# A change to a kernel

A Trainium2 kernel in raw Bass. Each change is traced through the code before it is run; then its result is given, and at the end why.

## The inputs

From the reference program:

~~~python
kernel_name = 'mk_conv_preact_d2_conv_nchw32_r2_8fecf5'
~~~

The reference program's inputs, by name, type and shape:

~~~text
x: float32 [8, 32, 192, 192]
L0_conv_w_off: float32 [64, 32, 3, 3]
L0_conv_b_off: float32 [64]
L0_conv_w_dcn: float32 [32, 32, 3, 3]
L0_conv_b_dcn: float32 [32]
L1_conv_w1: float32 [32, 64]
L1_conv_b1: float32 [64]
L1_conv_w2: float32 [64, 288]
L1_conv_b2: float32 [288]
~~~

## The kernel

This version passes the check below. Parts that the changes do not touch are left out, as marked.

~~~python
from contextlib import ExitStack
import numpy as np
import concourse.bass as bass
from concourse import mybir
F32 = mybir.dt.float32
BF16 = mybir.dt.bfloat16
U16 = mybir.dt.uint16
ALU = mybir.AluOpType
ACT = mybir.ActivationFunctionType
P = 128
C = 32
G = P // C
B, H, W = 8, 192, 192
HW = H * W
WP = W + 2
NB = 4
CHUNKS = H // (G * NB)
TOTAL = B * CHUNKS
HALF = NB // 2
N = NB * W
BLOCKS = H // G
HID = 64
EPS = 1e-5
CNT = HW // G
STILES = 8
SW = HW // G // STILES
XS, SS, YS, HS = 3, 3, 17, 4
ABOVE, MID, BELOW = 0, 1, 2
BANK = 512
Q = 2
CQ = C // Q
PAIRS = W // 2
PW = PAIRS + 2
OW = PAIRS + 1
DCN_STEP = 3
DW_STEP = 19
LAST = TOTAL - 1
TAIL = TOTAL - DW_STEP
TAPS = Q * 2 * 2 * 2
K_AVG, K_EYE, K_CEN = slice(0, P), slice(P, P + CQ), slice(P + CQ, P + CQ + TAPS)
K_SIGN = slice(P + CQ + TAPS, P + CQ + TAPS + 1)
K_ALL = P + CQ + TAPS + 1
# ... lines 43 to 50 stand in the diff
    return 3 + (n % CHUNKS in (0, CHUNKS - 1))
def s_dmas(n):
    return 2 + (n % CHUNKS % SS == 0) + 2 * (n % CHUNKS == CHUNKS - 1)
def r_dmas(n):
    return 1
def h_dmas(n):
    return 3 if n % CHUNKS == CHUNKS - 1 or n % YS == YS - 1 else 2
# ... lines 58 to 63 stand in the diff
    b, j = divmod(n, CHUNKS)
    return PADDED * b + (min(j, 2) + 1 if j < CHUNKS - 1 else PADDED)
def small_order():
    order = [("xm", 0), ("ob", 0)]
    for b in range(B + 1):
        if b:
            order += [("ym", b - 1), ("hid", b - 1), ("tap", b - 1), ("wb", b - 1)]
        if b + 1 < B:
# ... lines 72 to 78 stand in the diff
        def sem(name):
            return ctx.enter_context(nc.semaphore(name))
        xv = [sb(f"xv{s}", [P, 3, NB, WP]) for s in range(XS)]
        nb = [sb(f"nb{s}", [P, 3, NB, W]) for s in range(2)]
        du = [sb(f"du{s}", [P, NB, W]) for s in range(2)]
        dv = [sb(f"dv{s}", [P, NB, W]) for s in range(2)]
# ... lines 85 to 88 left out
        yr = sb("yr", [P, YS * NB, Q, PW])
        yh = sb("yh", [P, HS * NB, Q, PW])
        yf = sb("yf", [P, 2, Q, PW])
        ypad = [sb(f"ypad{s}", [P, Q, PW]) for s in range(2)]
        ot = [sb(f"ot{s}", [P, NB, Q, OW]) for s in range(2)]
        st = [sb(f"st{s}", [P, SW]) for s in range(2)]
# ... lines 95 to 108 left out
        w1r = sb("w1r", [P, Q, P])
        w2r = sb("w2r", [P, TAPS // 2, P])
        b2r = sb("b2r", [P, TAPS])
        b1c = sb("b1c", [P, 1])
# ... lines 113 to 115 left out
        zero = sb("zero", [P, 2 * WP])
        xs1 = sb("xs1", [P, STILES])
        xs2 = sb("xs2", [P, STILES])
        ys1 = [sb(f"ys1{s}", [P, Q, CHUNKS]) for s in range(2)]
        ys2 = [sb(f"ys2{s}", [P, CHUNKS]) for s in range(2)]
        xn = sb("xn", [P, 16])
        yn = sb("yn", [P, 16])
        half = sb("half", [P, 1])
        pv = sb("pv", [P, B])
        npiv = sb("npiv", [P, B])
        mx = [sb(f"mx{s}", [P, 1]) for s in range(2)]
        nmx = [sb(f"nmx{s}", [P, 1]) for s in range(2)]
        mvx = sb("mvx", [P, 2])
        rx = sb("rx", [P, 1])
        mvy = sb("mvy", [P, 2])
        ry = sb("ry", [P, 1])
        my_neg = sb("my_neg", [P, 1])
# ... lines 133 to 138 stand in the diff
        ob = [sb(f"ob{s}", [P, 2]) for s in range(2)]
        db = [sb(f"db{s}", [P, Q]) for s in range(2)]
        wb = sb("wb", [P, Q])
        z = ctx.enter_context(nc.psum_tensor("z", [P, 2, 2, BANK], F32))
        dc = ctx.enter_context(nc.psum_tensor("dc", [P, Q, BANK], F32))
        dw = ctx.enter_context(nc.psum_tensor("dw", [P, BANK], F32))
        sm = ctx.enter_context(nc.psum_tensor("sm", [P, BANK], F32))
# ... lines 146 to 148 left out
        cleared = sem("cleared")
        first_in = [sem(f"first_in{i}") for i in range(STILES)]
# ... lines 151 to 153 left out
        r_in = [sem(f"r_in{s}") for s in range(YS)]
        s_sh = [sem(f"s_sh{s}") for s in range(SS)]
        se_in = [sem(f"se_in{s}") for s in range(2)]
        y_sh = [sem(f"y_sh{s}") for s in range(HS)]
# ... lines 158 to 166 left out
        y_row = sem("y_row")
# ... lines 168 to 178 left out
        dcn_mm = sem("dcn_mm")
        y_done = sem("y_done")
        y_sq = sem("y_sq")
        dw_mm = sem("dw_mm")
        o_done = sem("o_done")
        small = sem("small")
        small_rd = sem("small_rd")
        x_tot = sem("x_tot")
        y_tot = sem("y_tot")
        x_step = sem("x_step")
        y_step = sem("y_step")
# ... lines 190 to 199 left out
        def wait(eng, s, value):
            if value > 0:
                eng.wait_ge(s, value)
# ... lines 203 to 206 left out
        def y_at(n):
            return n % YS * NB
# ... lines 209 to 218 left out
        def _(sp):
            def x_load(n):
                b, j = divmod(n, CHUNKS)
                k = j * NB
                wait(sp, x_free, n - XS + 1)
                v, done = xv[n % XS], x_in[n % XS]
                for view in range(3):
                    line, k0, k1 = P * k + C * (view - 1), 0, NB
                    if j == 0 and view == ABOVE:
                        sp.dma_start(v[C:P, view, 0, 1:W + 1], lines[b, 0:P - C, :]).then_inc(done, 16)
                        k0 = 1
                    if j == CHUNKS - 1 and view == BELOW:
                        sp.dma_start(v[0:P - C, view, NB - 1, 1:W + 1],
                                     lines[b, H * C - P + C:H * C, :]).then_inc(done, 16)
                        k1 = NB - 1
                    sp.dma_start(v[:, view, k0:k1, 1:W + 1],
                                 blocks_of(b, line + P * k0, k1 - k0)).then_inc(done, 16)
            def st_load(b, i):
                wait(sp, st_used, b * STILES + i - 1)
# ... lines 238 to 250 stand in the diff
                sp.wait_ge(sampled, n + 1)
                sp.wait_ge(s_pads, SS * b + min(j + 1, SS))
                wait(sp, dcn_mm, 2 * (n - 2))
                lo, hi = slice(0, P // 2), slice(P // 2, P)
                sp.dma_start(sh[lo, k:k + NB, :], sr[hi, k:k + NB, :]).then_inc(done, 16)
                if j == 0:
                    sp.dma_start(se[hi, b % 2, :], sr[lo, k, :]).then_inc(se_in[b % 2], 16)
                    sp.dma_start(fe[2 * C:3 * C, b % 2, :], sr[0:C, k, :]).then_inc(done, 16)
                    sp.dma_start(sh[hi, k:k + NB - 1, :], sr[lo, k + 1:k + NB, :]).then_inc(done, 16)
                elif k == 0:
                    sp.dma_start(sh[hi, SS * NB - 1, :], sr[lo, 0, :]).then_inc(done, 16)
                    sp.dma_start(sh[hi, 0:NB - 1, :], sr[lo, 1:NB, :]).then_inc(done, 16)
                else:
                    sp.dma_start(sh[hi, k - 1:k + NB - 1, :], sr[lo, k:k + NB, :]).then_inc(done, 16)
                if j == CHUNKS - 1:
                    sp.wait_ge(se_in[b % 2], 16 * (b // 2 + 1))
                    sp.dma_start(sh[hi, k + NB - 1, :], se[hi, b % 2, :]).then_inc(done, 16)
                    sp.dma_start(fe[C:2 * C, b % 2, :], sr[P - C:P, k + NB - 1, :]).then_inc(done, 16)
            def y_shift(n):
# ... lines 270 to 272 left out
                if j == 0:
                    sp.wait_ge(y_row, y_rows(b + 1))
                    wait(sp, e_in[b % 2], EDGES * 16 * (b // 2))
                    sp.dma_start(yf[hi, b % 2], yr[lo, k]).then_inc(f_in[b % 2], 16)
                if n != LAST:
                    wait(sp, dw_mm, Q * (n - HS + 1))
                sp.dma_start(to[lo], yr[hi, k:k + NB]).then_inc(done, 16)
                if j == CHUNKS - 1:
                    sp.wait_ge(f_in[b % 2], 16 * (b // 2 + 1))
                    sp.dma_start(to[hi, 0:NB - 1], yr[lo, k + 1:k + NB]).then_inc(done, 16)
                    sp.dma_start(to[hi, NB - 1], yf[hi, b % 2]).then_inc(done, 16)
                elif n % YS == YS - 1:
                    sp.dma_start(to[hi, 0:NB - 1], yr[lo, k + 1:k + NB]).then_inc(done, 16)
                    sp.dma_start(to[hi, NB - 1], yr[lo, 0]).then_inc(done, 16)
                else:
                    sp.dma_start(to[hi], yr[lo, k + 1:k + NB + 1]).then_inc(done, 16)
            def store(n):
                b, j = divmod(n, CHUNKS)
                sp.wait_ge(o_done, 2 * (n + 1))
                sp.dma_start(out[b, :, NB * j:NB * j + NB], ot[n % 2][:]).then_inc(o_out[n % 2], 16)
            sp.dma_start(pv[:], pivots).then_inc(pv_in, 16)
            for i in range(STILES):
                sp.dma_start(first_tile(yr, i), planes[0, i]).then_inc(first_in[i], 16)
            x_load(0)
            x_load(1)
            for i in range(TOTAL):
                b, o = divmod(i, CHUNKS)
                if 0 <= i - DW_STEP - 1:
                    store(i - DW_STEP - 1)
                for n in (i - DW_STEP + 1, i - DW_STEP + 2):
                    if 0 <= n < TOTAL and (n % CHUNKS == 0) == (n == i - DW_STEP + 1):
                        y_shift(n)
                if i:
# ... lines 306 to 323 stand in the diff
            store(TOTAL - CHUNKS - 3)
            y_shift(TOTAL - CHUNKS)
            y_shift(LAST)
            for n in range(TOTAL - CHUNKS + 1, LAST):
                y_shift(n)
                store(n - 3)
            for n in range(LAST - 3, TOTAL):
                store(n)
            for s in range(2):
                sp.wait_ge(o_out[s], 16 * TOTAL // 2)
        @block.tensor
        def _(pe):
            halves = (slice(0, 2 * C), slice(2 * C, P))
            def conv(acc, weights, whole, moved):
                for kx in range(3):
                    for m, view in zip(halves, (whole, moved)):
                        last = nc.tensor.matmul(acc[m], weights[:, kx, :], view[:, :, kx:kx + W],
                                                start=kx == 0, stop=kx == 2)
                return last
            def offsets(n, i):
                b, j = divmod(n, CHUNKS)
                v = xv[n % XS]
                if i == 0:
                    pe.wait_ge(x_in[n % XS], ring(n, XS, x_dmas))
# ... lines 348 to 350 left out
                wait(pe, z_read, 2 * (n - 1) + i + 1)
                for h in range(2):
                    k = slice(HALF * h, HALF * h + HALF)
                    last = conv(z[:, i, h, 0:HALF * W], wos[b % 2][:, i], v[:, ABOVE, k, :], v[:, BELOW, k, :])
                last.then_inc(off_mm, 1)
            def deform(n, q):
                b, j = divmod(n, CHUNKS)
                k = s_at(n)
                if q == 0:
                    if j == 0:
                        pe.wait_ge(wd_ok, b + 1)
                    pe.wait_ge(s_sh[n % SS], ring(n, SS, s_dmas))
                    if j < CHUNKS - 1:
                        pe.wait_ge(s_sh[(n + 1) % SS], ring(n + 1, SS, s_dmas))
# ... lines 365 to 367 left out
                wait(pe, y_done, Q * (n - 1) + q + 1)
                weights = wds[b % 2]
                whole, moved = sr[:, k:k + NB], sh[:, k:k + NB]
                for kx in range(3):
                    for r, view in enumerate((whole, moved)):
                        for h in range(2):
# ... lines 374 to 377 left out
                            last = nc.tensor.matmul(dc[m, q, 0:NB * PAIRS], weights[:, kx, q], view[:, :, cols],
                                                    start=first, stop=final)
                if j == CHUNKS - 1:
                    n3 = (NB - 1) * PAIRS
                    for kx in range(3):
                        for h in range(2):
                            m = slice(C * (2 + h), C * (2 + h) + C)
                            last = nc.tensor.matmul(dc[m, q, n3:n3 + PAIRS], wde[:, kx, q],
                                                    fe[:, b % 2, kx + h:kx + h + W - 1:2], start=False, stop=kx == 2)
                last.then_inc(dcn_mm, 1)
            def depthwise(n, q):
                b, j = divmod(n, CHUNKS)
                if q == 0:
                    if j == 0:
                        pe.wait_ge(wy_ok, b + 1)
                    if n == LAST:
                        pe.wait_ge(y_end, 16 * h_dmas(n))
                    else:
                        pe.wait_ge(y_sh[n % HS], ring(n, HS, h_dmas))
                    if j == CHUNKS - 1:
                        pe.wait_ge(e_in[b % 2], 16 * EDGES * (b // 2 + 1))
                if n < TAIL:
                    wait(pe, o_done, Q * n + q)
                elif n < TAIL + 2:
                    pe.wait_ge(z_read, 2 * LAST + n - TAIL + 1)
# ... lines 403 to 405 left out
                for t in range(2):
                    for m, view in zip(halves, (yr[:, k:k + NB, q], late(n)[:, :, q])):
                        last = nc.tensor.matmul(acc[m], wy[b % 2][:, q, t], view[:, :, t:t + OW],
                                                start=t == 0, stop=t == 1)
                last.then_inc(dw_mm, 1)
            def small_turn(what, b):
                wait(pe, small_rd, SMALL[what, b])
            def average(what, b, col, src):
                small_turn(what, b)
                nc.tensor.matmul(sm[:, col:col + src.shape[1]], kc[:, K_AVG], src, start=True, stop=True)\
                    .then_inc(small, 1)
            def x_mean(b):
                pe.wait_ge(x_tot, b + 1)
                average("xm", b, C_XM, xn[:, SUMS])
            def idle_products(count):
                for _ in range(count):
                    nc.tensor.matmul(z[:, 0, 0, 0:HALF * W], zero[:, 0:P], zero[:, 0:HALF * W], start=True, stop=True)
            def x_biases(b):
                pe.wait_ge(mr_ok, 2 * b + 1)
                small_turn("ob", b)
                mean = mr[b % 2][:]
                for i in range(2):
                    for m in halves:
                        nc.tensor.matmul(sm[m, C_OB + i:C_OB + i + 1], wo_sum[:, i], mean, start=True, stop=True)
                for q in range(Q):
                    for g in range(G):
                        last = nc.tensor.matmul(sm[C * g:C * g + C, C_DB + q:C_DB + q + 1], wd_sum[:, q], mean,
                                                start=True, stop=True)
                last.then_inc(small, 1)
            def y_means(b):
# ... lines 436 to 449 stand in the diff
                    last = nc.tensor.matmul(sm[:, C_TAP + t:C_TAP + TAPS:TAPS // 2], w2r[:, t, :], hid[:],
                                            start=True, stop=True)
                last.then_inc(small, 1)
            def y_bias(b):
                pe.wait_ge(wy_ok, b + 1)
                small_turn("wb", b)
                for q in range(Q):
                    for t in range(2):
                        for m in halves:
# ... lines 459 to 465 stand in the diff
            x_mean(0)
            idle_products(2)
            x_biases(0)
            for i in range(TOTAL):
                b, o = divmod(i, CHUNKS)
                c, d = i - DW_STEP, i - DCN_STEP
# ... lines 472 to 517 left out
        def _(act):
            def offset(n, i):
# ... lines 520 to 523 left out
                wait(act, sampled, n - 1)
# ... lines 525 to 537 left out
            def sides(n):
                s, v = n % 2, xv[n % XS]
                act.wait_ge(x_in[n % XS], ring(n, XS, x_dmas))
                act.wait_ge(pads, pads_set(n))
                wait(act, sampled, n - 1)
                nc.scalar.activation(nb[s][:, :, :, 1:W], v[:, :, :, 1:W], ACT.Copy)
                nc.scalar.activation(nb[s][:, :, :, 0:1], v[:, :, :, 2:3], ACT.Copy).then_inc(sided, 1)
            def mirror_row(n):
# ... lines 546 to 548 left out
                kw = dict(func=ACT.Identity, bias=half[q]) if top else dict(func=ACT.Copy)
                nc.scalar.activation(out=mv[n % 2][q, k, :], in_=zero[q, 0:W], **kw).then_inc(mirror, 1)
            def finish(n, h):
                act.wait_ge(dw_mm, 2 * n + h + 1)
                if h == 0:
                    wait(act, o_out[n % 2], 16 * (n // 2))
                nc.scalar.activation(ot[n % 2][:, :, h], dw_bank(n, h).rearrange("p (k w) -> p k w", w=OW),
                                     ACT.Identity, bias=wb[:, h:h + 1]).then_inc(o_done, 1)
            def x_sums(b, i):
                s = i % 2
                act.wait_ge(st_in[s], (b - 1) * (16 * STILES // 2) + 16 * (i // 2 + 1))
                nc.scalar.activation(st[s][:], st[s][:], ACT.Identity, bias=npiv[:, b:b + 1],
                                     accum_out=xs1[:, i:i + 1]).then_inc(centred, 1)
# ... lines 562 to 571 stand in the diff
                    .then_inc(y_sq, 1)
            def totals(first, second, to_first, to_second, signal):
                nc.scalar.activation(first, first, ACT.Identity, scale=1.0 / CNT, accum_out=to_first)
                nc.scalar.activation(second, second, ACT.Identity, scale=1.0 / CNT,
                                     accum_out=to_second).then_inc(signal, 1)
            def x_totals(b):
                act.wait_ge(st_used, (b + 1) * STILES)
                totals(xs1[:], xs2[:], xn[:, 0:1], xn[:, 1:2], x_tot)
            def y_totals(b):
                act.wait_ge(y_sq, (b + 1) * CHUNKS)
                sums = ys1[b % 2]
                nc.scalar.activation(yj[:, 0:Q], sums[:], ACT.Identity, scale=1.0 / CNT, accum_out=yn[:, 0:1])
                for q in range(Q):
                    nc.scalar.activation(yj[:, Q + q], sums[:, q], ACT.Identity, scale=Q / CNT,
                                         accum_out=ymq[:, q:q + 1])
                nc.scalar.activation(ys2[b % 2][:], ys2[b % 2][:], ACT.Identity, scale=1.0 / CNT,
                                     accum_out=yn[:, 1:2]).then_inc(y_tot, 1)
            def read(what, b, dst, src, func=ACT.Identity, **kw):
                act.wait_ge(small, SMALL[what, b] + 1)
                nc.scalar.activation(dst, src, func, **kw).then_inc(small_rd, 1)
            def hidden_read(b):
                act.wait_ge(small, SMALL["hid", b] + 1)
                for half_of, m in enumerate((slice(0, HID), slice(HID, P))):
                    last = nc.scalar.activation(hid[m, half_of:half_of + 1], sm[m, C_HID:C_HID + 1], ACT.Relu,
                                                bias=b1c[m], scale=1.0 / (2 * G))
                last.then_inc(small_rd, 1)
            def off_bias(b):
                act.wait_ge(small, SMALL["ob", b] + 1)
                nc.scalar.activation(ob[b % 2][:, 0:1], sm[:, C_OB:C_OB + 1], ACT.Identity, bias=bo[:, 0:1],
                                     scale=0.5)
                nc.scalar.activation(ob[b % 2][:, 1:2], sm[:, C_OB + 1:C_OB + 2], ACT.Identity,
                                     bias=bo[:, 1:2], scale=0.5)
                for q in range(Q):
                    last = nc.scalar.activation(db[b % 2][:, q:q + 1], sm[:, C_DB + q:C_DB + q + 1], ACT.Identity,
                                                bias=bd[:, q:q + 1])
                last.then_inc(small_rd, 1)
                act.wait_ge(small_rd, SMALL["ob", b] + 1)
            act.wait_ge(piv, 1)
            for i in range(STILES):
                act.wait_ge(first_in[i], 16)
                wait(act, st_used, i - 1)
                nc.scalar.activation(first_tile(yh, i % 2), first_tile(yr, i), ACT.Square, bias=npiv[:, 0:1],
                                     accum_out=xs2[:, i:i + 1]).then_inc(st_used, 1)
            act.wait_ge(first_sum, STILES)
            x_totals(0)
            act.wait_ge(loaded, LOADED)
            nc.scalar.activation(bo[:], bo[:], ACT.Copy, scale=0.5).then_inc(bo_half, 1)
            act.wait_ge(bo_half, 1)
            read("xm", 0, mvx[:], sm[:, C_XM:C_XM + 2])
            sides(0)
            off_bias(0)
# ... lines 623 to 628 stand in the diff
                        x_totals(b + 1)
                if b and o == 4:
                    read("ym", b - 1, mvy[:], sm[:, C_YM:C_YM + 2])
                if b and o == 5:
                    hidden_read(b - 1)
                if b and o == 6:
                    read("tap", b - 1, tapr[:], sm[:, C_TAP:C_TAP + TAPS])
                if b + 1 < B and o == 10:
                    read("xm", b + 1, mvx[:], sm[:, C_XM:C_XM + 2])
                if b and o == 0:
# ... lines 639 to 645 stand in the diff
                offset(i, 0)
                side(i, 0)
                size(i, 0)
                offset(i, 1)
                side(i, 1)
                size(i, 1)
                if c >= 0:
                    finish(c, 1)
                if e >= 0:
                    y_square(e)
                if b and o == 3:
                    y_totals(b - 1)
                if i + 1 < TOTAL:
                    sides(i + 1)
# ... lines 660 to 670 stand in the diff
            finish_both(TAIL + 3)
            read("ym", B - 1, mvy[:], sm[:, C_YM:C_YM + 2])
            finish_both(TAIL + 4)
            hidden_read(B - 1)
            finish_both(TAIL + 5)
# ... lines 676 to 682 stand in the diff
        @block.vector
        def _(dve):
            def select(n):
                b, j = divmod(n, CHUNKS)
                s, v, q = n % 2, xv[n % XS], nb[n % 2]
                at = n * LERPS
                dve.wait_ge(sided, n + 1)
                dve.wait_ge(prepped, 4 * n + 1)
                m3 = mu[s][:].bitcast(U16).unsqueeze(1).to_broadcast([P, 3, NB, W])
                nc.vector.copy_predicated(q[:, :, :, 1:W - 1], m3[:, :, :, 1:W - 1],
                                          v[:, :, :, 3:W + 1]).then_inc(lerp, 1)
                m1 = mv[s][:].bitcast(U16)
                dve.wait_ge(prepped, 4 * n + 3)
                if j in (0, CHUNKS - 1):
                    dve.wait_ge(mirror, 2 * b + 1 + (j > 0))
                dve.wait_ge(lerp, at + 1)
                nc.vector.copy_predicated(v[:, ABOVE, :, 1:W + 1], m1, v[:, BELOW, :, 1:W + 1]).then_inc(lerp, 1)
                nc.vector.copy_predicated(q[:, ABOVE], m1, q[:, BELOW]).then_inc(lerp, 1)
            def blend(n):
                s, v, q, k = n % 2, xv[n % XS], nb[n % 2], s_at(n)
                at = n * LERPS
                two, own = q[:, ABOVE:MID + 1], v[:, ABOVE:MID + 1, :, 1:W + 1]
                u2 = du[s][:].unsqueeze(1).to_broadcast([P, 2, NB, W])
                dve.wait_ge(lerp, at + 3)
                nc.vector.tensor_tensor(two, two, own, ALU.subtract).then_inc(lerp, 1)
                dve.wait_ge(lerp, at + 4)
                dve.wait_ge(prepped, 4 * n + 4)
                nc.vector.tensor_tensor(two, two, u2, ALU.mult).then_inc(lerp, 1)
                dve.wait_ge(lerp, at + 5)
                nc.vector.tensor_tensor(two, two, own, ALU.add).then_inc(x_free, 1)
                dve.wait_ge(x_free, n + 1)
                nc.vector.tensor_tensor(q[:, ABOVE], q[:, ABOVE], q[:, MID], ALU.subtract).then_inc(lerp, 1)
                dve.wait_ge(lerp, at + 6)
                nc.vector.tensor_tensor(q[:, ABOVE], q[:, ABOVE], dv[s][:], ALU.mult).then_inc(lerp, 1)
                wait(dve, dcn_mm, 2 * (n - 2))
                if n >= SS:
                    dve.wait_ge(s_sh[n % SS], ring(n - SS, SS, s_dmas))
# ... lines 720 to 739 stand in the diff
                wait(dve, first_sum, i)
                nc.vector.scalar_tensor_tensor(
                    out=st[0][:], in0=first_tile(yr, i), scalar=npiv[:, 0:1],
                    in1=zero[:, 0:1].to_broadcast([P, SW]), op0=ALU.add, op1=ALU.add,
                    accum_out=xs1[:, i:i + 1]).then_inc(first_sum, 1)
            dve.wait_ge(x_step, 2)
            top, v, m = slice(0, C), xv[0], mx[0]
            nc.vector.tensor_scalar(v[top, ABOVE, 0, 1:W + 1], zero[top, 0:W], m[top], None, ALU.add)\
                .then_inc(x_row, 1)
            dve.wait_ge(x_row, 1)
            for view in (ABOVE, BELOW):
                last = nc.vector.tensor_scalar(v[:, view, :, 0:WP:WP - 1],
                                               zero[:, 0:2 * NB].rearrange("p (k e) -> p k e", e=2), m[:], None,
                                               ALU.add)
            last.then_inc(pads, 1)
# ... lines 755 to 770 stand in the diff
            def x_norm(b):
                at = b * X_STEPS
                mean = mvx[:, 0:1]
                pool.wait_ge(small_rd, SMALL["xm", b] + 1)
                tt(mx[b % 2][:], mean, npiv[:, b:b + 1], ALU.subtract).then_inc(x_step, 1)
                tt(nmx[b % 2][:], npiv[:, b:b + 1], mean, ALU.subtract).then_inc(x_step, 1)
                tt(xn[:, M_SQ], mean, mean, ALU.mult).then_inc(x_step, 1)
                pool.wait_ge(x_step, at + 3)
                tt(xn[:, V_ALL], mvx[:, 1:2], xn[:, M_SQ], ALU.subtract).then_inc(x_step, 1)
                pool.wait_ge(x_step, at + 4)
# ... lines 781 to 787 stand in the diff
                if b >= 2:
                    pool.wait_ge(off_mm, 2 * CHUNKS * (b - 1))
                if b:
                    ts(wos[b % 2][:], wo[:], rx[:], None, ALU.mult).then_inc(wo_ok, 1)
                if b >= 2:
                    pool.wait_ge(dcn_mm, 2 * CHUNKS * (b - 1))
                ts(wds[b % 2][:], wd[:], rx[:], None, ALU.mult).then_inc(wd_ok, 1)
            def edge_weights(b):
                wait(pool, dcn_mm, Q * CHUNKS * b)
                pool.wait_ge(mr_ok, 2 * b + 2)
                ts(wde[:], wdc[:], rxs[:], None, ALU.mult).then_inc(we_ok, 1)
                pool.wait_ge(we_ok, b + 1)
            def set_pads(n):
                b, j = divmod(n, CHUNKS)
                v, m = xv[n % XS], mx[b % 2]
                wait(pool, off_mm, 2 * (n - XS + 1))
                if j in (0, CHUNKS - 1):
                    wait(pool, x_free, n - XS + 1)
                    if j > 0 and b + 1 < B:
                        pool.wait_ge(x_step, X_STEPS * (b + 2))
# ... lines 808 to 810 left out
                    ts(v[q, view, k, 1:W + 1], zero[q, 0:W], m[q], None, ALU.add).then_inc(x_row, 1)
# ... lines 812 to 815 left out
                for view in (ABOVE, BELOW):
                    last = ts(v[:, view, :, 0:WP:WP - 1],
                              zero[:, 0:2 * NB].rearrange("p (k e) -> p k e", e=2), m[:], None, ALU.add)
                last.then_inc(pads, 1)
            def set_s_pads(n):
                b = n // CHUNKS
                k = s_at(n)
                wait(pool, dcn_mm, 2 * (n - SS + 1))
                ts(sr[:, k:k + NB, 0:WP:WP - 1], zero[:, 0:2 * NB].rearrange("p (k e) -> p k e", e=2),
                   mx[b % 2][:], None, ALU.add).then_inc(s_pads, 1)
            def set_edges(b):
                if b >= 2:
                    pool.wait_ge(dcn_mm, Q * CHUNKS * (b - 1))
                pool.wait_ge(pads, pads_set(CHUNKS * b + 2))
                for at, q in enumerate((slice(0, C), slice(P - C, P))):
                    ts(fe[q, b % 2, :], zero[q, 0:WP], mx[b % 2][q], None, ALU.add).then_inc(h_pads, 1)
                    pool.wait_ge(h_pads, 2 * b + at + 1)
# ... lines 833 to 841 stand in the diff
                ts(yn[:, V_EPS], yn[:, V_ALL], EPS, None, ALU.add).then_inc(y_step, 1)
                pool.wait_ge(y_step, at + 4)
                tt(ry[:], yn[:, V_EPS], half[:], ALU.pow).then_inc(y_step, 1)
# ... lines 845 to 851 stand in the diff
                if y_at(last) < y_at(first):
                    runs = [(y_at(first), YS * NB), (0, y_at(last) + NB)]
# ... lines 854 to 862 stand in the diff
                k, to = y_at(n) + NB - 1, late(n)
                pool.wait_ge(y_row, y_rows(b + 1))
                if n == LAST:
                    pool.wait_ge(y_end, 16 * h_dmas(n))
                else:
                    pool.wait_ge(y_sh[n % HS], ring(n, HS, h_dmas))
                for p0 in (P - 3 * CQ, P - CQ):
                    pool.dma_start(yr[p0:p0 + CQ, k], ypad[b % 2][p0:p0 + CQ]).then_inc(e_in[b % 2], 16)
                for p0 in (0, C):
                    pool.dma_start(to[p0:p0 + CQ, NB - 1], ypad[b % 2][p0:p0 + CQ]).then_inc(e_in[b % 2], 16)
            def y_weights(b):
# ... lines 874 to 897 stand in the diff
            pool.wait_ge(w_sums, 2)
            tt(wo_sum[:], wo_sum[:], wo[:, :, 2], ALU.add).then_inc(w_sums, 1)
            tt(wd_sum[:], wd_sum[:], wd[:, 2], ALU.add).then_inc(w_sums, 1)
            pool.wait_ge(w_sums, 4)
            x_norm(0)
            x_weights(0)
# ... lines 904 to 909 stand in the diff
                    set_pads(i + 2)
                if o == 0:
                    set_edges(b)
# ... lines 913 to 919 stand in the diff
                    set_y_pads(b - 1)
                if b >= 2 and o == 5:
                    set_y_edges(b - 2)
                if b and o == 6:
                    y_weights(b - 1)
                if o == 6:
                    edge_weights(b)
                if b + 1 < B and o == 10:
                    x_norm(b + 1)
                if o == 10:
                    set_pads(i + 1)
                if b + 1 < B and o == 11:
# ... lines 932 to 937 stand in the diff
            y_weights(B - 1)
            set_y_edges(B - 1)
def finish_out(got):
    got = np.asarray(got).reshape(B, 2, 2, 2, CQ, BLOCKS, Q, OW)
    image = np.empty((B, CQ, Q, BLOCKS, 2, 2, PAIRS, 2), got.dtype)
    for h in range(2):
        image[..., h] = got[:, :, 1 - h, ..., h:h + PAIRS].transpose(0, 3, 5, 4, 1, 2, 6)
    return np.roll(image.reshape(B, C, H, W), 2, axis=2)
def kernel(x, L0_conv_w_off, L0_conv_b_off, L0_conv_w_dcn, L0_conv_b_dcn, L1_conv_w1, L1_conv_b1,
# ... lines 947 to 949 left out
    p = np.arange(P)
    pc = p % CQ
    pr, ph, po = p // (2 * C), p // C % 2, p // CQ % 2
    order = np.arange(C).reshape(CQ, Q).T.reshape(C)
    consts = np.zeros((P, K_ALL), np.float32)
# ... lines 955 to 957 left out
    asc = np.ascontiguousarray
# ... lines 959 to 965 left out
    w2 = np.zeros((2, HID, TAPS // 2, P), chan_w2.dtype)
    b2 = np.zeros((P, TAPS), chan_b2.dtype)
    for at, (q, t, h, o) in enumerate(np.ndindex(Q, 2, 2, 2)):
        ky, kx = 2 * pr + po - o, 2 * t + ph - h
        on = (ky >= 0) & (ky <= 2) & (kx >= 0) & (kx <= 2)
        c = Q * pc + q
        w2[q, :, at % (TAPS // 2), on] = chan_w2[:, c[on], ky[on], kx[on]].T
        b2[on, at] = chan_b2[c[on], ky[on], kx[on]]
        consts[:, P + CQ + at] = (ky == 1) & (kx == 1)
    xc = asc(np.asarray(x)[:, order])
    w_dcn = bands(asc(L0_conv_w_dcn)[order][:, order].transpose(2, 1, 3, 0))
    w_edge = np.zeros((G, C, 3, Q, 2, CQ), np.float32)
    by_row = w_dcn.reshape(G, C, 3, 2, Q, CQ)
    w_edge[2, ..., 0, :] = w_edge[3, ..., 0, :] = by_row[2, ..., 0, :, :]
    w_edge[1, ..., 1, :] = w_edge[0, ..., 1, :] = by_row[1, ..., 1, :, :]
    rows = np.roll(np.asarray(x), -1, axis=2).reshape(B, CQ, Q, CHUNKS, NB, 2, 2, PAIRS, 2)
    xr = np.zeros((B, CHUNKS, 2, 2, 2, CQ, NB, Q, PW), np.float32)
    xr[..., 1:PAIRS + 1] = rows.transpose(0, 3, 5, 8, 6, 1, 4, 2, 7)
    arrays = {
        "x": asc(xc.transpose(0, 2, 1, 3)),
        "planes": asc(xc.reshape(B, C, G, STILES, SW).transpose(0, 3, 2, 1, 4)).reshape(B, STILES, P, SW),
        "w_off": bands(asc(L0_conv_w_off).reshape(C, 2, C, 3, 3)[order][:, :, order].transpose(3, 2, 1, 4, 0)),
        "b_off": asc(np.tile(asc(L0_conv_b_off).reshape(C, 2)[order], (G, 1))),
        "w_dcn": asc(w_dcn.reshape(P, 3, 2, Q, CQ).transpose(0, 1, 3, 2, 4)).reshape(P, 3, Q, C),
        "b_dcn": asc(asc(L0_conv_b_dcn).reshape(CQ, Q)[pc]),
        "w1": asc(np.tile(asc(L1_conv_w1).reshape(CQ, Q, HID)[pc], (1, 1, 2))),
        "b1": asc(np.tile(asc(L1_conv_b1), 2)).reshape(P, 1),
        "w2": w2.reshape(P, TAPS // 2, P),
        "b2": b2,
        "consts": consts,
# ... lines 996 to 1001 stand in the diff
    args = [nc.dram_tensor(name, a.shape, mybir.dt.from_np(a.dtype), kind="ExternalInput").ap()
            for name, a in maps.items()]
    out = nc.dram_tensor("out", (B, P, BLOCKS, Q, OW), F32, kind="ExternalOutput").ap()
    block_kernel(nc, *args, out)
    got = run_bass_kernel_spmd(nc, [maps], core_ids=[0]).results[0]["out"]
    return finish_out(got)
~~~

## The check

Each version is built for the chip and then run in the instruction-level simulator with its race detector on. The run must end, and the outputs must be finite and agree with the reference within bounds. A version can fail by a data race, a semaphore race, a deadlock, NaN or inf, wrong values, a read of memory that it has not written, or a refusal by the build. The simulator fills memory that was never written with NaN and refuses most reads of bytes that still belong to an earlier tile.

## Change 1, to the kernel above

~~~diff
--- before.py
+++ after.py
@@ -43,8 +43,8 @@
 SUMS, M_REL, M_SQ, V_ALL, V_EPS = slice(0, 2), *(slice(i, i + 1) for i in range(2, 6))
 C_XM, C_OB, C_DB, C_YM, C_HID, C_TAP, C_WB = 0, 2, 4, 6, 8, 9, 9 + TAPS
 BANDS = [(g, o) for o in range(2) for g in range(G) if 0 <= g - o <= 2]
-LOADED, LOADED_LATE = 16 * 6, 16 * 4
-X_STEPS, Y_STEPS = 6, 10
+LOADED, LOADED_LATE = 16 * 6, 16 * 5
+X_STEPS, Y_STEPS = 7, 11
 LERPS = 7
 PADDED = 4
 def x_dmas(n):
@@ -58,6 +58,7 @@
 def ring(n, slots, dmas):
     return 16 * sum(dmas(m) for m in range(n % slots, n + 1, slots))
 EDGES = 4
+STAGED = STILES * SW // (Q * PW)
 def y_rows(b):
     return sum(2 + (CHUNKS * m % YS > (CHUNKS * m + CHUNKS - 1) % YS) for m in range(b))
 def pads_set(n):
@@ -72,7 +73,7 @@
             order += [("xm", b + 1), ("ob", b + 1)]
     return {key: i for i, key in enumerate(order)}
 SMALL = small_order()
-def block_kernel(nc, x, planes, w_off, b_off, w_dcn, b_dcn, w1, b1, w2, b2, consts, xr, w_edge, pivots, out):
+def block_kernel(nc, x, planes, w_off, b_off, w_dcn, b_dcn, w1, b1, w2, b2, consts, xr, w_edge, pivots, w1x, out):
     with ExitStack() as ctx:
         def sb(name, shape, dt=F32):
             return ctx.enter_context(nc.sbuf_tensor(name, shape, dt))
@@ -133,6 +134,10 @@
         yj = sb("yj", [P, 2 * Q, CHUNKS])
         ymq = sb("ymq", [P, Q])
         pooled = sb("pooled", [P, Q])
+        pooled_x = sb("pooled_x", [P, 1])
+        xdev = [sb(f"xdev{s}", [P, 1]) for s in range(2)]
+        my = sb("my", [P, 1])
+        w1xr = sb("w1xr", [P, P])
         hid = sb("hid", [P, 2])
         tapr = sb("tapr", [P, TAPS])
         tap = sb("tap", [P, TAPS])
@@ -238,13 +243,6 @@
                 if b == 1 and i == 0:
                     sp.wait_ge(first_sum, STILES)
                 sp.dma_start(st[i % 2][:], planes[b, i]).then_inc(st_in[i % 2], 16)
-            def residual(n):
-                b, j = divmod(n, CHUNKS)
-                k = y_at(n)
-                wait(sp, dw_mm, Q * (n - YS + 1))
-                if n >= YS:
-                    sp.wait_ge(y_sh[(n - YS) % HS], ring(n - YS, HS, h_dmas))
-                sp.dma_start(yr[:, k:k + NB], xr[b, j]).then_inc(r_in[n % YS], 16)
             def s_shift(n):
                 b, j = divmod(n, CHUNKS)
                 k, done = s_at(n), s_sh[n % SS]
@@ -306,18 +304,13 @@
                     s_shift(i - 1)
                 if i + 2 < TOTAL:
                     x_load(i + 2)
-                if 0 <= i - DCN_STEP:
-                    residual(i - DCN_STEP)
                 if b + 1 < B and o < STILES:
                     st_load(b + 1, o)
             y_shift(TAIL + 2)
-            residual(LAST - 2)
             store(TAIL - 1)
-            residual(LAST - 1)
             y_shift(TAIL + 3)
             store(TAIL)
             s_shift(LAST)
-            residual(LAST)
             for n in range(TAIL + 4, TOTAL - CHUNKS):
                 y_shift(n)
                 store(n - 3)
@@ -436,14 +429,14 @@
                 pe.wait_ge(y_tot, b + 1)
                 average("ym", b, C_YM, yn[:, 0:2])
             def hidden(b):
-                pe.wait_ge(y_step, Y_STEPS * b + 7)
+                pe.wait_ge(y_step, Y_STEPS * b + 8)
                 if b == 0:
                     pe.wait_ge(loaded_late, LOADED_LATE)
                 small_turn("hid", b)
                 for q in range(Q):
-                    last = nc.tensor.matmul(sm[:, C_HID:C_HID + 1], w1r[:, q], pooled[:, q:q + 1],
-                                            start=q == 0, stop=q == Q - 1)
-                last.then_inc(small, 1)
+                    nc.tensor.matmul(sm[:, C_HID:C_HID + 1], w1r[:, q], pooled[:, q:q + 1], start=q == 0, stop=False)
+                nc.tensor.matmul(sm[:, C_HID:C_HID + 1], w1xr[:], pooled_x[:], start=False, stop=True)\
+                    .then_inc(small, 1)
             def taps(b):
                 small_turn("tap", b)
                 for t in range(TAPS // 2):
@@ -459,7 +452,7 @@
                             last = nc.tensor.matmul(sm[m, C_WB + q:C_WB + q + 1], wy[b % 2][:, q, t], my_neg[:],
                                                     start=t == 0, stop=t == 1)
                 last.then_inc(small, 1)
-            pe.wait_ge(cleared, 3)
+            pe.wait_ge(cleared, 4)
             pe.wait_ge(first_in[STILES - 3], 16)
             idle_products(4)
             pe.wait_ge(loaded, LOADED)
@@ -562,10 +555,22 @@
                 act.wait_ge(centred, (b - 1) * STILES + i + 1)
                 nc.scalar.activation(st[s][:], st[s][:], ACT.Square,
                                      accum_out=xs2[:, i:i + 1]).then_inc(st_used, 1)
+            def evacuate(n):
+                b, j = divmod(n, CHUNKS)
+                k = y_at(n)
+                wait(act, dw_mm, Q * (n - YS + 1))
+                if n >= YS:
+                    act.wait_ge(y_sh[(n - YS) % HS], ring(n - YS, HS, h_dmas))
+                for q in range(Q):
+                    act.wait_ge(dcn_mm, Q * n + q + 1)
+                    nc.scalar.activation(yr[:, k:k + NB, q, 1:PAIRS + 1],
+                                         dc[:, q, 0:NB * PAIRS].rearrange("p (k w) -> p k w", w=PAIRS),
+                                         ACT.Identity, bias=db[b % 2][:, q:q + 1],
+                                         accum_out=ys1[b % 2][:, q, j:j + 1]).then_inc(y_done, 1)
             def y_square(n):
                 b, j = divmod(n, CHUNKS)
                 k = y_at(n)
-                act.wait_ge(y_done, Q * (n + 1))
+                act.wait_ge(r_in[n % YS], ring(n, YS, r_dmas))
                 wait(act, y_sq, n)
                 nc.scalar.activation(junk[:].rearrange("p (k q w) -> p k q w", q=Q, w=PAIRS),
                                      yr[:, k:k + NB, :, 1:PAIRS + 1], ACT.Square, bias=nmx[b % 2][:], accum_out=ys2[b % 2][:, j:j + 1])\
@@ -623,6 +628,8 @@
             for i in range(TOTAL):
                 b, o = divmod(i, CHUNKS)
                 c, e = i - DW_STEP, i - DCN_STEP - 1
+                if e >= 0:
+                    evacuate(e)
                 if b + 1 < B and 1 < o <= STILES + 1:
                     x_sums(b + 1, o - 2)
                     if o == STILES + 1:
@@ -639,7 +646,7 @@
                     off_bias(b)
                 if b and o == 7:
                     wait(act, o_done, Q * CHUNKS * (b - 1))
-                    read("wb", b - 1, wb[:], sm[:, C_WB:C_WB + Q], bias=mvy[:, 0:1])
+                    read("wb", b - 1, wb[:], sm[:, C_WB:C_WB + Q], bias=my[:])
                     act.wait_ge(small_rd, SMALL["wb", b - 1] + 1)
                 if c >= 0:
                     finish(c, 0)
@@ -660,11 +667,15 @@
             def finish_both(n):
                 for q in range(Q):
                     finish(n, q)
+            evacuate(LAST - 3)
+            finish_both(TAIL)
             y_square(LAST - 3)
-            finish_both(TAIL)
+            evacuate(LAST - 2)
+            finish_both(TAIL + 1)
             y_square(LAST - 2)
-            finish_both(TAIL + 1)
             finish_both(TAIL + 2)
+            evacuate(LAST - 1)
+            evacuate(LAST)
             y_square(LAST - 1)
             y_square(LAST)
             y_totals(B - 1)
@@ -676,7 +687,7 @@
             read("tap", B - 1, tapr[:], sm[:, C_TAP:C_TAP + TAPS])
             finish_both(TAIL + 6)
             act.wait_ge(o_done, Q * CHUNKS * (B - 1))
-            read("wb", B - 1, wb[:], sm[:, C_WB:C_WB + Q], bias=mvy[:, 0:1])
+            read("wb", B - 1, wb[:], sm[:, C_WB:C_WB + Q], bias=my[:])
             act.wait_ge(small_rd, SMALL["wb", B - 1] + 1)
             for n in range(TOTAL - CHUNKS, TOTAL):
                 finish_both(n)
@@ -720,20 +731,7 @@
                 dve.wait_ge(lerp, at + 7)
                 nc.vector.tensor_tensor(sr[:, k:k + NB, 1:W + 1], q[:, ABOVE], q[:, MID], ALU.add)\
                     .then_inc(sampled, 1)
-            def evacuate(n):
-                b, j = divmod(n, CHUNKS)
-                k = y_at(n)
-                dve.wait_ge(r_in[n % YS], ring(n, YS, r_dmas))
-                if j == 0:
-                    dve.wait_ge(small_rd, SMALL["ob", b] + 1)
-                for q in range(Q):
-                    y = yr[:, k:k + NB, q, 1:PAIRS + 1]
-                    dve.wait_ge(dcn_mm, Q * n + q + 1)
-                    nc.vector.scalar_tensor_tensor(
-                        out=y, in0=dc[:, q, 0:NB * PAIRS].rearrange("p (k w) -> p k w", w=PAIRS),
-                        scalar=db[b % 2][:, q:q + 1], in1=y, op0=ALU.add, op1=ALU.add,
-                        accum_out=ys1[b % 2][:, q, j:j + 1]).then_inc(y_done, 1)
-            dve.wait_ge(cleared, 3)
+            dve.wait_ge(cleared, 4)
             dve.wait_ge(piv, 1)
             for i in range(STILES):
                 dve.wait_ge(first_in[i], 16)
@@ -755,16 +753,9 @@
             dve.wait_ge(loaded, LOADED)
             dve.wait_ge(x_step, X_STEPS)
             nc.vector.tensor_scalar(wos[0][:], wo[:], rx[:], None, ALU.mult).then_inc(wo_ok, 1)
-            for i in range(TOTAL - 1):
+            for i in range(TOTAL):
                 select(i)
                 blend(i)
-                if 0 <= i - DCN_STEP:
-                    evacuate(i - DCN_STEP)
-            select(LAST)
-            evacuate(LAST - 3)
-            blend(LAST)
-            for n in range(LAST - 2, TOTAL):
-                evacuate(n)
         @block.gpsimd
         def _(pool):
             ts, tt = nc.gpsimd.tensor_scalar, nc.gpsimd.tensor_tensor
@@ -781,7 +772,8 @@
                 ts(xn[:, V_EPS], xn[:, V_ALL], EPS, None, ALU.add).then_inc(x_step, 1)
                 pool.wait_ge(x_step, at + 5)
                 tt(rx[:], xn[:, V_EPS], half[:], ALU.pow).then_inc(x_step, 1)
-                pool.wait_ge(x_step, at + 6)
+                tt(xdev[b % 2][:], xn[:, 0:1], mean, ALU.subtract).then_inc(x_step, 1)
+                pool.wait_ge(x_step, at + 7)
             def x_weights(b):
                 tt(mr[b % 2][:], nmx[b % 2][:], rx[:], ALU.mult).then_inc(mr_ok, 1)
                 tt(rxs[:], kc[:, K_SIGN], rx[:], ALU.mult).then_inc(mr_ok, 1)
@@ -833,9 +825,8 @@
             def y_norm(b):
                 at = b * Y_STEPS
                 pool.wait_ge(small_rd, SMALL["ym", b] + 1)
-                tt(yn[:, M_REL], mvy[:, 0:1], nmx[b % 2][:], ALU.add).then_inc(y_step, 1)
-                pool.wait_ge(y_step, at + 1)
-                tt(yn[:, M_SQ], yn[:, M_REL], yn[:, M_REL], ALU.mult).then_inc(y_step, 1)
+                tt(my[:], mvy[:, 0:1], mx[b % 2][:], ALU.add).then_inc(y_step, 1)
+                tt(yn[:, M_SQ], mvy[:, 0:1], mvy[:, 0:1], ALU.mult).then_inc(y_step, 1)
                 pool.wait_ge(y_step, at + 2)
                 tt(yn[:, V_ALL], mvy[:, 1:2], yn[:, M_SQ], ALU.subtract).then_inc(y_step, 1)
                 pool.wait_ge(y_step, at + 3)
@@ -845,7 +836,8 @@
                 tt(pooled[:], ymq[:], mvy[:, 0:1].to_broadcast([P, Q]), ALU.subtract).then_inc(y_step, 1)
                 pool.wait_ge(y_step, at + 6)
                 ts(pooled[:], pooled[:], ry[:], None, ALU.mult).then_inc(y_step, 1)
-                ts(my_neg[:], mvy[:, 0:1], -1.0, None, ALU.mult)
+                ts(pooled_x[:], xdev[b % 2][:], ry[:], float(Q), ALU.mult, ALU.mult).then_inc(y_step, 1)
+                ts(my_neg[:], my[:], -1.0, None, ALU.mult)
             def set_y_pads(b):
                 first, last = CHUNKS * b, CHUNKS * b + CHUNKS - 1
                 runs = [(y_at(first), y_at(last) + NB)]
@@ -854,9 +846,9 @@
                 for k0, k1 in runs:
                     ts(yr[:, k0:k1, :, 0:PW:PW - 1].rearrange("p k q e -> p (k q) e"),
                        zero[:, 0:2 * Q * (k1 - k0)].rearrange("p (k e) -> p k e", e=2),
-                       mvy[:, 0:1], None, ALU.add).then_inc(y_row, 1)
+                       my[:], None, ALU.add).then_inc(y_row, 1)
                 wait(pool, e_in[b % 2], 16 * EDGES * (b // 2))
-                ts(ypad[b % 2][:].rearrange("p q w -> p (q w)"), zero[:, 0:Q * PW], mvy[:, 0:1], None,
+                ts(ypad[b % 2][:].rearrange("p q w -> p (q w)"), zero[:, 0:Q * PW], my[:], None,
                    ALU.add).then_inc(y_row, 1)
             def set_y_edges(b):
                 n = CHUNKS * b + CHUNKS - 1
@@ -874,24 +866,30 @@
                 at = b * Y_STEPS
                 pool.wait_ge(small_rd, SMALL["tap", b] + 1)
                 tt(tap[:], tapr[:], b2r[:], ALU.add).then_inc(y_step, 1)
-                pool.wait_ge(y_step, at + 8)
+                pool.wait_ge(y_step, at + 9)
                 ts(tap[:], tap[:], ry[:], None, ALU.mult).then_inc(y_step, 1)
-                pool.wait_ge(y_step, at + 9)
+                pool.wait_ge(y_step, at + 10)
                 tt(tap[:], tap[:], kc[:, K_CEN], ALU.add).then_inc(y_step, 1)
-                pool.wait_ge(y_step, at + 10)
+                pool.wait_ge(y_step, at + 11)
                 if b >= 2:
                     pool.wait_ge(dw_mm, 2 * CHUNKS * (b - 1))
                 tt(wy[b % 2][:].rearrange("p q t (s c) -> p (q t s) c", c=CQ),
                    kc[:, K_EYE].unsqueeze(1).to_broadcast([P, TAPS, CQ]),
                    tap[:].unsqueeze(2).to_broadcast([P, TAPS, CQ]), ALU.mult).then_inc(wy_ok, 1)
+            def add_residual(n):
+                b, j = divmod(n, CHUNKS)
+                k = y_at(n)
+                pool.wait_ge(y_done, Q * (n + 1))
+                pool.dma_start(yr[:, k:k + NB], xr[b, j], accum_op=ALU.add).then_inc(r_in[n % YS], 16)
             nc.gpsimd.memset(zero[:], 0.0).then_inc(cleared, 1)
             nc.gpsimd.memset(half[:], -0.5).then_inc(cleared, 1)
             nc.gpsimd.memset(hid[:], 0.0).then_inc(cleared, 1)
+            nc.gpsimd.memset(yr[:, STAGED:, :, 0:PW:PW - 1].rearrange("p k q e -> p (k q) e"), 0.0).then_inc(cleared, 1)
             for t, a in ((kc, consts), (wo, w_off), (bo, b_off), (wd, w_dcn), (bd, b_dcn), (wdc, w_edge)):
                 pool.dma_start(t[:], a).then_inc(loaded, 16)
             pool.wait_ge(pv_in, 16)
             ts(npiv[:], pv[:], -1.0, None, ALU.mult).then_inc(piv, 1)
-            pool.wait_ge(cleared, 3)
+            pool.wait_ge(cleared, 4)
             pool.wait_ge(loaded, LOADED)
             tt(wo_sum[:], wo[:, :, 0], wo[:, :, 1], ALU.add).then_inc(w_sums, 1)
             tt(wd_sum[:], wd[:, 0], wd[:, 1], ALU.add).then_inc(w_sums, 1)
@@ -904,6 +902,8 @@
             pool.wait_ge(pads, 1)
             for i in range(TOTAL):
                 b, o = divmod(i, CHUNKS)
+                if i > DCN_STEP:
+                    add_residual(i - DCN_STEP - 1)
                 if o == 0:
                     if b == 0:
                         set_pads(i + 1)
@@ -913,7 +913,7 @@
                 if o < SS:
                     set_s_pads(i)
                 if i == 0:
-                    for t, a in ((w1r, w1), (b1c, b1), (w2r, w2), (b2r, b2)):
+                    for t, a in ((w1r, w1), (w1xr, w1x), (b1c, b1), (w2r, w2), (b2r, b2)):
                         pool.dma_start(t[:], a).then_inc(loaded_late, 16)
                 if b and o == 4:
                     y_norm(b - 1)
@@ -932,6 +932,8 @@
                     set_pads(i + 1)
                     x_weights(b + 1)
                     set_pads(i + 2)
+            for n in range(LAST - DCN_STEP, TOTAL):
+                add_residual(n)
             set_y_edges(B - 2)
             y_norm(B - 1)
             set_y_pads(B - 1)
@@ -996,6 +998,7 @@
         "xr": xr.reshape(B, CHUNKS, P, NB, Q, PW),
         "w_edge": w_edge.reshape(P, 3, Q, C),
         "pivots": asc(np.tile(np.asarray(x)[:, ::Q, 0, 0].T, (P // CQ, 1))),
+        "w1x": asc(np.tile(asc(L1_conv_w1).reshape(CQ, Q, HID)[pc, po], (1, 2))),
     }
     nc = bacc.Bacc("TRN2", target_bir_lowering=False, num_devices=1)
     maps = {f"in_{name}": a for name, a in arrays.items()}
~~~

### Trace

1. The hunks, in order:
   - Constants: LOADED_LATE 5×16, X_STEPS 7, Y_STEPS 11, new STAGED; new argument w1x.
   - New SBUF tensors pooled_x, xdev, my, w1xr.
   - SP: `residual` and its calls go (yr, r_in).
   - PE: hidden waits for Y_STEPS·b+8 and gains a w1xr product into sm; `cleared` becomes 4.
   - ACT: gains evacuate (dc to yr, ys1, y_done); y_square waits on r_in; wb bias becomes my.
   - ACT tail: reordered.
   - DVE: evacuate goes; its loop becomes select and blend.
   - Pool: x_norm gains xdev; y_norm and pads use my, and y_weights is renumbered.
   - Pool: add_residual, an accumulating DMA of xr into yr, r_in; a fourth memset on yr pads; w1x load.
   - Host: array w1x.

2. Sizes. CHUNKS = 192/16 = 12, TOTAL = 96, PAIRS = 96, PW = 98, Q·PW = 196. yr has 17·4 = 68 rows, so 13328 elements per partition. SW = 36864/4/8 = 1152. STILES·SW = 9216. Growth in SBUF is about 130 floats per partition, which is small.

3. Constants. Late loads are w1r, w1xr, b1c, w2r, b2r: five, matching 16·5. x_step: mx, nmx, M_SQ, V_ALL, V_EPS, rx, xdev make 7. y_step: my 1, M_SQ 2, V_ALL 3, V_EPS 4, ry 5, pooled 6, pooled scaled 7, pooled_x 8, tap 9, 10, 11. Hidden's +8 and the waits at+9, at+10, at+11 agree. `cleared` gets four increments, and PE, DVE and Pool wait for 4.

4. hidden: is the chain a single accumulation group? q=0 starts, q=1 continues, w1xr stops; all write sm column C_HID on 128 partitions. w1xr is [P,P], and w1x is [pc, po] of (16,2,64), giving (128,64), tiled to (128,128). loaded_late at 80 covers it for b=0. Closed.

5. xdev: `tt(xdev[b % 2][:], xn[:, 0:1], mean, ...)`. xn[:,0:1] comes from x_totals(b), ordered through x_tot, the average and small_rd. Its next write is x_totals(b+1), later on ACT than off_bias(b), which needs x_biases(b) and so mr_ok, issued behind `pool.wait_ge(x_step, at + 7)`. Closed.

6. my: written at the head of y_norm; `pool.wait_ge(y_step, at + 2)` covers that increment and M_SQ before pooled, my_neg and pads run. ACT reads it for wb after small, which follows wy_ok. The next y_norm waits for small_rd of "ym" of the next image, which follows that wb read in ACT's order. Closed.

7. evacuate on ACT. The bias db is written by off_bias, which ends `act.wait_ge(small_rd, SMALL["ob", b] + 1)` on the same engine, so the removed DVE wait on small_rd is replaced. First trip e=0 at i=4 waits dcn_mm ≥ 1 then 2. For n=17, dw_mm ≥ 2 and y_sh[0] at ring(0) are required, so slot 0's old readers are done. PSUM write is not involved; ACT reads dc bank q and PE's next write there waits y_done. Legal operands. Closed.

8. add_residual. `accum_op=ALU.add` is issued from gpsimd, and the Trainium skill says per-element accumulate belongs to SWDGE, so the engine is legal. It waits `y_done, Q * (n + 1)`, so both halves have landed. The skill's DMA page warns that nothing holds the destination between an accumulate's read and its write. Does anything else write those rows in between? Interior: y_square reads only after r_in; set_y_pads(b) follows y_norm(b), which follows y_totals, y_sq for all 12 chunks and therefore r_in. Another image's rows lie in other slots. At n=95 the tail loop adds residuals 92 to 95, ahead of y_norm(B-1), and ACT's y_square(LAST) waits on them. Closed by `act.wait_ge(r_in[n % YS], ...)`.

9. y_shift's lines 270 to 272 are left out; for j=0 `sp.wait_ge(y_row, y_rows(b + 1))` is printed, and later shifts of that image follow it on SP, so residuals have landed there.

10. The accumulate reads the pad columns too. On first use these must hold something: hence the new memset `yr[:, STAGED:, :, 0:PW:PW - 1]`, with rows below STAGED relying on the staged planes. STAGED = 9216 // 196 = 47, since 47·196 = 9212. Rows 0 to 46 therefore hold 9212 elements, four fewer than the staging needs. Does the memset overlap the staging?

11. Staging: `sp.dma_start(first_tile(yr, i), planes[0, i]).then_inc(first_in[i], 16)`, with i = 0..7, each [P, 1152]. first_tile's body is left out. DVE pairs it with `st[0][:]` of shape [P, SW], and the formula for STAGED counts staging in whole rows of 196, so the tiles are flat runs. From offset 0, tile 7 occupies 8064 to 9215. Row 47 begins at 9212, so tile 7 covers row 47, q=0, columns 0 to 3. Disjoint flat tiles totalling 9216 elements cannot avoid row 47: below it only 9212 elements exist, and above it there are 13328 − 9212 = 4116.

12. The memset's first element in row 47 is column 0 of q=0, flat 9212, on all 128 partitions. Tile 7's DMA writes the same four bytes. What orders them? SP's opening lines are the pv load and the eight first-tile loads, with no wait on `cleared`. Pool's opening lines are the four memsets, with no wait on first_in; pv_in is waited only later, and only for pv. So neither write is behind the other.

13. Could the readers' waits hide it? DVE waits `cleared, 4` and `first_in[i], 16` before reading tile 7, and ACT comes through piv and first_in. These order reads after both writes, not the writes with each other. If the memset lands last, one sample per partition of 9216 becomes 0 in the sums, a change too slight to fail values by itself. The conflict remains an unordered write pair.

14. Weighing: counts, new operands and the moved evacuation hold. The printed startup leaves tile 7's DMA and Pool's new yr memset overlapping at element 9212, on every schedule unordered. The only uncertainty is first_tile's unseen body, though its shape and size leave little room. The forecast is a data race at startup.

Verdict before the run: it fails with a data race (chance of passing: 10 in 100).

### Result

The version failed with a data race.

~~~text
RaceCondition: Single-core race (core 0)
WRITE(yr) without proper synchronization with prior op WRITE(yr) which is Pool instruction #8, but this WRITE is only synchronized with Pool instructions through #4. The current op is SDMA packets on HWDGE queue of SP (qSPDynamicHW) engines 0,1,2,3,4,5,6,7,8,9,10,11,12,13,14,15 (#8 on engine 0).
Prior Instruction I-14153 :  PL Memset out=[dt.float32@yr_set+9212:[[13328, 128], [98, 42], [97, 2]]] mode=Const constant=0  update:S[cleared]++1
Current Instruction I-60 :  SP DMACopy out=[dt.float32@yr_set+8064:[[13328, 128], [1, 1152]]] in=[dt.float32@in_planes_set+1032192:[[1152, 128], [1, 1152]]] queue=qSPDynamicHW mode=Copy oob_is_err=True cce_op=AluOpType.bypass single_packet=False ant_dge_precooked=True  update:S[first_in7]+=16
~~~

## Trying a fix

Steps 11 to 13 found it: Pool memset I-14153 begins at 9212; tile 7's SP DMA I-60 covers 8064 to 9215. The DMA must follow `cleared` 4. Rounding `STAGED` up instead would leave row 47's other three pad elements unwritten for the accumulate.

~~~diff
--- before.py
+++ after.py
@@ -291,4 +291,6 @@
             sp.dma_start(pv[:], pivots).then_inc(pv_in, 16)
             for i in range(STILES):
+                if i == STILES - 1:
+                    sp.wait_ge(cleared, 4)
                 sp.dma_start(first_tile(yr, i), planes[0, i]).then_inc(first_in[i], 16)
             x_load(0)
~~~

Only tile 7 meets the memset, and it now lands after all four clears, so element 9212 keeps its sample and row 47's other pads stay zero. Pool's memsets wait for nothing, so SP cannot deadlock there; no count or space changes. The remaining risk is a fault that the startup race hid, most likely in the new accumulating DMA or in yr slot reuse, where ACT writes now replace loads from SP's ring. Chance of passing: 66 in 100.

The patched version passed the check.

The pass confirms that holding tile 7's load until `cleared` reaches 4 cures the race and that no fault was hidden behind it in the simulator; the patched version was not run on a chip. On SP `x_load(0)` and `x_load(1)` also come behind the wait, though neither touches `yr`. "The DMA must follow `cleared` 4" is too strong: a memset that left out element 9212 would need no wait. The printed startup shows no second place to mend.

## Why change 1 failed

Two writes of the same bytes need an ordering, as the message's complaint of missing synchronization states; the Trainium skill's big-picture page also calls unsynced concurrent access to one memory a real hazard. Before the change no printed memset touched `yr`, and the plain residual copy wrote whole rows, pads included. The result on a chip could be wrong: if the memset lands last before the sums read the tile, one staged sample per partition becomes 0.

The trace in hindsight. Steps 10 to 13 decided it: the floor to 47, the boundary, tile 7's range and the absence of a wait between the two writers hold when recounted. Step 11's 4116 elements above row 47 include that row's own 196; above the row lie 3920. Two side remarks are too strong. Step 11 says that disjoint tiles cannot avoid row 47, but seven tiles (8064 elements) could lie below it and the eighth in rows 48 to 67, which hold 3920; it is the placement from offset 0 that puts the end of tile 7 in row 47. Step 8 says that another image's rows lie in other slots, but with 17 slots and 12 chunks per image chunk 17, of image 1, reuses slot 0 of image 0; the waits on `dw_mm` and `y_sh` in `evacuate` guard that reuse. Neither remark changes the verdict. Steps 11 and 14 rested on the left-out body of `first_tile`; the message settles it, printing a flat run of one tile's length. Step 9 rested partly on left-out lines of `y_shift`; the pass of the patched version, which keeps that code, found no fault there in the simulator. Step 13's remark that one zeroed sample is too slight to fail values is a guess, not run.

To carry over. When a change adds an initialising write beside a buffer that is also staged by DMA, recompute the boundary in elements, check whether the division is exact, and, where the two ranges overlap, look for a wait that orders the two writers.
